# A change to a kernel

A Trainium2 kernel in raw Bass. Each change is traced through the code before it is run; then its result is given, and at the end why.

## The inputs

From the reference program:

~~~python
kernel_name = 'mk_hybrid_d1_jaxref_r8_d96b87'
~~~

The reference program's inputs, by name, type and shape:

~~~text
L0_attn_a_x: float32 [8, 256, 128]
L0_attn_a_Wq: float32 [128, 128]
L0_attn_a_gq: float32 [128]
L0_attn_a_bq: float32 [128]
L0_attn_a_mq: float32 [128]
L0_attn_a_vq: float32 [128]
L0_attn_a_Wk: float32 [128, 128]
L0_attn_a_gk: float32 [128]
L0_attn_a_bk: float32 [128]
L0_attn_a_mk: float32 [128]
L0_attn_a_vk: float32 [128]
L0_attn_a_Wv: float32 [128, 128]
L0_attn_a_gv: float32 [128]
L0_attn_a_bv: float32 [128]
L0_attn_a_mv: float32 [128]
L0_attn_a_vv: float32 [128]
L0_attn_a_Wo: float32 [128, 128]
L0_attn_a_bo: float32 [128]
L0_attn_b_Wq: float32 [16, 128, 64]
L0_attn_b_Wk: float32 [16, 128, 64]
L0_attn_b_Wv: float32 [16, 128, 64]
L0_attn_b_Wo: float32 [16, 64, 128]
L0_attn_b_bq: float32 [16, 64]
L0_attn_b_bk: float32 [16, 64]
L0_attn_b_bv: float32 [16, 64]
L0_attn_b_bo: float32 [128]
L0_ffn_w_gate: int32 [384, 128]
L0_ffn_w_up: int32 [384, 128]
L0_ffn_w_down: int32 [128, 384]
~~~

## The kernel

This version passes the check below.

~~~python
from contextlib import ExitStack
import concourse.bass as bass
from concourse import mybir
P = 128
ALU = mybir.AluOpType
ACT = mybir.ActivationFunctionType
F32 = mybir.dt.float32
F32R = mybir.dt.float32r
I32 = mybir.dt.int32
B, N, D = 8, 256, 128
H, A = 16, 64
F = 384
T = N // P
FC = F // P
U = H // 2
LAST = B * U
LAG = 2
SC = N + P
HALF = 512
HALVES = (slice(0, A), slice(A, P))
EPS = 1e-5
W_SCALE = 1.0 / 127.0
SCORE_SCALE = A ** -0.5
A_STDP, W_OFF, INV_TAU = 0.9, 0.9, 2.0
BIG = 1e30
HEADS = {
    "PE": {"qk": -1.278, "scores": 0.0, "transposes": 2.693, "sum": 3.069},
    "ACT": {"exp1": 0.39, "exp0": 0.465, "pt0": 2.199, "z": 2.767},
    "DVE": {"qk": -1.106, "mask": 0.271, "inverse": 1.471, "pt1": 2.768},
    "POOL": {"norm": 3.377},
}
JOBS = {
    "PE": {"lntA": -13.279, "qkv1": -11.912, "qkv0": -11.79, "qkv2": -11.621, "mean": -11.189, "vwo": -10.379, "aout": -8.824,
           "lntF": -7.173, "gF2": -6.912, "gF0": -6.231, "gF1": -5.901, "dnF": -4.868, "lntB": -2.081, "v1": -0.598, "v0": 2.174,
           "v2": 2.54, "v3": 5.174, "out1": 11.339, "out0": 11.606, "lntP": 15.151, "gP0": 15.974, "gP1": 17.023, "gP2": 19.248,
           "dnP": 22.701},
    "ACT": {"lntA": -13.676, "qkv1": -12.132, "qkv0": -12.082, "qkv2": -11.911, "dist": -11.122, "vwo": -9.804, "lntF": -7.757,
            "gF2": -7.358, "gF1": -6.484, "gF0": -5.949, "lntB": -2.593, "v1": -1.024, "v0": 1.872, "v2": 2.838, "v3": 5.325,
            "lntP": 14.668, "gP0": 15.543, "gP1": 17.278, "gP2": 19.168},
    "DVE": {"lnsA": -17.445, "lntA": -13.062, "mean": -11.026, "sign": -10.221, "aout": -8.363, "lnsF": -8.221, "lntF": -6.887,
            "gF2": -5.959, "gF1": -5.688, "gF0": -5.336, "dnF": -4.681, "lnsB": -4.289, "lntB": -1.706, "out1": 11.28, "out0": 11.876,
            "lnsP": 12.736, "lntP": 15.51, "gP0": 16.543, "gP1": 18.175, "gP2": 19.143, "dnP": 22.856},
    "POOL": {"lnsA": -13.523, "sv": -10.311, "stdp": -8.267, "lnsF": -6.527, "lnsB": -2.301, "bo": 8.947, "lnsP": 16.052},
}
ONCE = {
    "PE": {"bo": -7.196},
    "ACT": {"w0": -19.802, "w1": -17.798, "w3": -14.741, "w5": -10.773, "w2": -5.195, "w4": -4.286},
    "DVE": {"bv": -12.471, "bo": -6.68},
    "POOL": {"w0": -22.399, "w1": -12.777, "w2": -2.943, "w3": -1.872, "w4": 0.687, "w5": 2.435},
}
BANK = {"qk": 0, "lntA": 3, "qkv0": 0, "qkv1": 1, "qkv2": 3, "mean": 2, "vwo": 1, "aout": 2, "lntF": 2, "gF0": 2, "gF1": 3, "gF2": 1,
        "dnF": 2, "lntB": 2, "v0": 0, "v1": 1, "v2": 1, "v3": 3, "bo": 3, "out0": 1, "out1": 3, "lntP": 3, "gP0": 2, "gP1": 3, "gP2": 0,
        "dnP": 3}
EARLY = ("lnsA", "lntA", "qkv0", "qkv1", "qkv2", "sv", "mean", "dist", "sign", "stdp", "vwo", "aout", "lnsF", "lntF", "gF0", "gF1", "gF2", "dnF")
START = [0, 7.97, 16.07, 24.07, 32.01, 40.05, 48.03, 56.07]
def order(engine):
    steps = []
    for name, at in HEADS[engine].items():
        steps += [((m | 1 if name == "sum" else m) + at, name, m) for m in range(LAST)]
    for name, at in JOBS[engine].items():
        steps += [((START[b] if name in EARLY else U * b) + at, name, b) for b in range(B)]
    for name, at in ONCE[engine].items():
        steps.append((at, name, 0))
    return [(name, n) for _, name, n in sorted(steps)]
def bank_turns():
    turns, count = {}, [0] * 4
    for name, n in order("PE"):
        if name in BANK:
            count[BANK[name]] += 1
            turns[name, n] = count[BANK[name]]
    return turns
def build(nc, x_d, wa_d, ga_d, woa_d, boa_d, wqkv_d, wo_d, bqk_d, bv_d, bo_d, wg_d, wu_d, wd_d, out_d):
    x_view = x_d.rearrange("(t p) d -> p t d", p=P)
    out_view = out_d.rearrange("(t p) d -> p t d", p=P)
    turns = bank_turns()
    with ExitStack() as ctx:
        def sb(name, shape, dt=F32):
            return ctx.enter_context(nc.sbuf_tensor(name, shape, dt))
        def sem(name):
            return ctx.enter_context(nc.semaphore(name))
        wa = sb("wa", [P, 3, D])
        wa_hi, wa_lo = sb("wa_hi", [P, 3, D], F32R), sb("wa_lo", [P, 3, D], F32R)
        ga = sb("ga", [P, 4, 3])
        ga_scale, ga_bias, ga_rs, ga_tmp = sb("ga_scale", [P, 3]), sb("ga_bias", [P, 3]), sb("ga_rs", [P, 3]), sb("ga_tmp", [P, 3])
        woa, boa = sb("woa", [P, D]), sb("boa", [P, D])
        wqkv = sb("wqkv", [P, 3, H * A])
        wqkv_hi, wqkv_lo = sb("wqkv_hi", [P, 3, H * A], F32R), sb("wqkv_lo", [P, 3, H * A], F32R)
        wo, bqk, bv = sb("wo", [P, U, D]), sb("bqk", [P, U, 2]), sb("bv", [P, U])
        bo, bv_all, bo_all = sb("bo", [P, D]), sb("bv_all", [P, U, P]), sb("bo_all", [P, D])
        wg_i, wu_i, wd_i = sb("wg_i", [P, F], I32), sb("wu_i", [P, F], I32), sb("wd_i", [P, FC, D], I32)
        wg, wu, wd = sb("wg", [P, F], F32R), sb("wu", [P, F], F32R), sb("wd", [P, FC, D])
        ident = sb("ident", [P, P])
        mask = sb("mask", [P, N])
        mean_w = sb("mean_w", [P, P])
        minus_half = sb("minus_half", [P, T])
        warm = sb("warm", [P, 1])
        x = sb("x", [P, B * T, D])
        stats, mv, rstd, xn = ({k: sb(f"{n}_{k}", [P, T, w]) for k in "AFBP"} for n, w in (("stats", 6), ("mv", 2), ("rstd", 1), ("xn", D)))
        var = {k: sb(f"var_{k}", [P, T]) for k in "AFBP"}
        xt_hi, xt_lo = ({k: sb(f"{n}_{k}", [P, N], F32R) for k in "AFP"} for n in ("xt_hi", "xt_lo"))
        rt_hi, rt_lo = sb("rt_hi", [P, 2, N], F32R), sb("rt_lo", [P, 2, N], F32R)
        t_qkv = sb("t_qkv", [P, 3, N])
        sv, tq, ntk, vwo = sb("sv", [P, N]), sb("tq", [P, N]), sb("ntk", [P, T]), sb("vwo", [P, T, D])
        dist, expd, less, signed, stdp = (sb(n, [P, T, N]) for n in ("dist", "expd", "less", "signed", "stdp"))
        xb = sb("xb", [P, T, D])
        gate_t, gated, hid = ({k: sb(f"{n}_{k}", [P, FC, N]) for k in "FP"} for n in ("gate_t", "gated", "hid"))
        qk = sb("qk", [P, 3, 2, N])
        v = sb("v", [P, 2, T, H * A])
        neg_s = sb("neg_s", [P, 2, 2, SC])
        neg_max, row_sum, row_inv = sb("neg_max", [P, 4, 4]), sb("row_sum", [P, 4, 4]), sb("row_inv", [P, 4, 4])
        prob = sb("prob", [P, 3, 2, SC])
        prob_t = sb("prob_t", [P, 4, 2, SC])
        zt = sb("zt", [P, 2, U, N])
        bank = [ctx.enter_context(nc.psum_tensor(f"bank{i}", [P, 512], F32)) for i in range(8)]
        ring, z_ps, G = bank[0:3], bank[3], bank[4:8]
        ld_x = [sem(f"ld_x{b}") for b in range(B)]
        ld_o, ld_a, ld_f, ld_w, ld_b = (sem(n) for n in ("ld_o", "ld_a", "ld_f", "ld_w", "ld_b"))
        consts = sem("consts")
        consts_in = sem("consts_in")
        wa_ready, ga_v, ga_pow, ga_ready, wf_ready = sem("wa_ready"), sem("ga_v"), sem("ga_pow"), sem("ga_ready"), sem("wf_ready")
        w_hi, w_lo, bv_s = [sem(f"w_hi{i}") for i in range(6)], [sem(f"w_lo{i}") for i in range(6)], sem("bv_s")
        link_s, pool_link = sem("link"), sem("pool_link")
        var_s, rstd_s, xn_s = ({k: sem(f"{n}_{k}") for k in "AFBP"} for n in ("var_s", "rstd_s", "xn_s"))
        hi_s = {k: sem(f"hi_s_{k}") for k in "AFBP"}
        g_full, g_free = [sem(f"g_full{i}") for i in range(4)], [sem(f"g_free{i}") for i in range(4)]
        sv_s, less_s, dist_s, exp_s, sign_s, stdp_s, xb_s, xbo_s = (sem(n) for n in
            ("sv_s", "less_s", "dist_s", "exp_s", "sign_s", "stdp_s", "xb_s", "xbo_s"))
        gate_s = {k: [sem(f"gate_s_{k}{c}") for c in range(FC)] for k in "FP"}
        s_full, s_masked, p_inv, p_norm = sem("s_full"), sem("s_masked"), sem("p_inv"), sem("p_norm")
        p_exp = [sem("p_exp0"), sem("p_exp1")]
        pt_full, pt_sb_a, pt_sb_b, pv_done, z_sb = (sem(n) for n in ("pt_full", "pt_sb_a", "pt_sb_b", "pv_done", "z_sb"))
        stored = sem("stored")
        def full(eng, job, n):
            eng.wait_ge(g_full[BANK[job]], turns[job, n])
        def freed(eng, job, n):
            eng.wait_ge(g_free[BANK[job]], turns[job, n])
        def home(job):
            return G[BANK[job]], g_full[BANK[job]], g_free[BANK[job]]
        def s_bank(m, e):
            return ring[(4 * m + e) % 3]
        def t_bank(m, e):
            return ring[(4 * (m + LAG) + 2 + e) % 3]
        def queries(m, h):
            return prob_t[:, m % 4, :, :].rearrange("p e (j s) -> p (e j) s", s=P)[:, :, HALVES[h]]
        block = ctx.enter_context(nc.Block())
        @block.sync
        def _(sp):
            sp.dma_start(x[:, 0:T, :], x_view[:, 0:T, :]).then_inc(ld_x[0], 16)
            for dst, src in ((ga, ga_d), (wa, wa_d)):
                sp.dma_start(dst[:], src).then_inc(ld_a, 16)
            for dst, src in ((woa, woa_d), (boa, boa_d)):
                sp.dma_start(dst[:], src).then_inc(ld_o, 16)
            for dst, src in ((wg_i, wg_d), (wu_i, wu_d), (wd_i, wd_d)):
                sp.dma_start(dst[:], src).then_inc(ld_f, 16)
            for b in range(1, B):
                sp.dma_start(x[:, b * T:(b + 1) * T, :], x_view[:, b * T:(b + 1) * T, :]).then_inc(ld_x[b], 16)
            for dst, src in ((bqk, bqk_d), (wo, wo_d), (bv, bv_d), (bo, bo_d)):
                sp.dma_start(dst[:], src).then_inc(ld_b, 16)
            for b in range(B):
                freed(sp, "dnP", b)
                sp.dma_start(out_view[:, b * T:(b + 1) * T, :], x[:, b * T:(b + 1) * T, :]).then_inc(stored, 16)
            sp.wait_ge(stored, 16 * B)
        @block.tensor
        def _(pe):
            def split3(out, w_hi_ap, w_lo_ap, r_hi_ap, r_lo_ap):
                nc.tensor.matmul(out, w_hi_ap, r_hi_ap, start=True, stop=False)
                nc.tensor.matmul(out, w_lo_ap, r_hi_ap, start=False, stop=False)
                return nc.tensor.matmul(out, w_hi_ap, r_lo_ap, start=False, stop=True)
            def take(job, n):
                if turns[job, n] > 1:
                    pe.wait_ge(g_free[BANK[job]], turns[job, n] - 1)
            def side(job, b):
                out, done, _ = home(job)
                if job.startswith("lnt"):
                    k = job[3]
                    if job == "lntA" and b == 0:
                        pe.wait_ge(consts, 1)
                    pe.wait_ge(xn_s[k], b + 1)
                    take(job, b)
                    for j in range(T):
                        last = nc.tensor.transpose(out[:, j * P:(j + 1) * P], xn[k][:, j, :], ident[:])
                    last.then_inc(done, 1)
                elif job.startswith("qkv"):
                    w = int(job[3])
                    if b == 0:
                        pe.wait_ge(wa_ready, 1)
                    freed(pe, "lntA", b)
                    take(job, b)
                    split3(out[:, 0:N], wa_hi[:, w, :], wa_lo[:, w, :], xt_hi["A"][:], xt_lo["A"][:]).then_inc(done, 1)
                elif job == "mean":
                    freed(pe, "qkv0", b)
                    freed(pe, "qkv1", b)
                    take(job, b)
                    nc.tensor.matmul(out[:, 0:N], mean_w[:], t_qkv[:, 0, :], start=True, stop=True)
                    for j in range(T):
                        last = nc.tensor.matmul(out[:, N + j:N + j + 1], t_qkv[:, 1, j * P:(j + 1) * P], mean_w[:, 0:1], start=True, stop=True)
                    last.then_inc(done, 1)
                elif job == "vwo":
                    if b == 0:
                        pe.wait_ge(ld_o, 32)
                    pe.wait_ge(sv_s, b + 1)
                    take(job, b)
                    for j in range(T):
                        last = nc.tensor.matmul(out[:, j * D:(j + 1) * D], sv[:, j * P:(j + 1) * P], woa[:], start=True, stop=True)
                    last.then_inc(done, 1)
                elif job == "aout":
                    freed(pe, "vwo", b)
                    pe.wait_ge(stdp_s, b + 1)
                    take(job, b)
                    for q in range(T):
                        for k in range(T):
                            last = nc.tensor.matmul(out[:, q * D:(q + 1) * D], stdp[:, k, q * P:(q + 1) * P], vwo[:, k, :],
                                                    start=(k == 0), stop=(k == T - 1))
                    last.then_inc(done, 1)
                elif job[0] == "g":
                    k, c = job[1], int(job[2])
                    if b == 0:
                        pe.wait_ge(wf_ready, 1)
                    freed(pe, f"lnt{k}", b)
                    cs = slice(c * P, (c + 1) * P)
                    take(job, b)
                    for w, cols in ((wg, slice(0, N)), (wu, slice(N, 2 * N))):
                        nc.tensor.matmul(out[:, cols], w[:, cs], xt_hi[k][:], start=True, stop=False)
                        last = nc.tensor.matmul(out[:, cols], w[:, cs], xt_lo[k][:], start=False, stop=True)
                    last.then_inc(done, 1)
                elif job in ("dnF", "dnP"):
                    k = job[2]
                    for c in range(FC):
                        freed(pe, f"g{k}{c}", b)
                    take(job, b)
                    for j in range(T):
                        for c in range(FC):
                            last = nc.tensor.matmul(out[:, j * D:(j + 1) * D], hid[k][:, c, j * P:(j + 1) * P], wd[:, c, :],
                                                    start=(c == 0), stop=(c == FC - 1))
                    last.then_inc(done, 1)
                elif job == "bo":
                    pe.wait_ge(bv_s, 1)
                    take(job, b)
                    for u in range(U):
                        last = nc.tensor.matmul(out[:, 0:D], bv_all[:, u, :], wo[:, u, :], start=(u == 0), stop=(u == U - 1))
                    last.then_inc(done, 1)
                elif job in ("out0", "out1"):
                    j = int(job[3])
                    pe.wait_ge(z_sb, U // 2 * (b + 1))
                    take(job, b)
                    for u in range(U):
                        last = nc.tensor.matmul(out[:, 0:D], zt[:, b % 2, u, j * P:(j + 1) * P], wo[:, u, :], start=(u == 0), stop=(u == U - 1))
                    last.then_inc(done, 1)
                elif job[0] == "v":
                    g, j = divmod(int(job[1]), T)
                    freed(pe, "lntB", b)
                    if b == 0:
                        pe.wait_ge(w_lo[4 + g], 1)
                    take(job, b)
                    hs = slice(g * HALF, (g + 1) * HALF)
                    js = slice(j * P, (j + 1) * P)
                    split3(out[:], rt_hi[:, b % 2, js], rt_lo[:, b % 2, js], wqkv_hi[:, 2, hs], wqkv_lo[:, 2, hs]).then_inc(done, 1)
            def projections(m):
                b, u = divmod(m, U)
                W, done, _ = home("qk")
                if u == 0:
                    freed(pe, "lntB", b)
                if m in (0, U // 2):
                    pe.wait_ge(w_lo[m // (U // 2)], 1)
                    pe.wait_ge(w_lo[2 + m // (U // 2)], 1)
                take("qk", m)
                us = slice(u * P, (u + 1) * P)
                for w in range(2):
                    last = split3(W[:, w * N:(w + 1) * N], wqkv_hi[:, w, us], wqkv_lo[:, w, us], rt_hi[:, b % 2, :], rt_lo[:, b % 2, :])
                last.then_inc(done, 1)
            def scores(m):
                freed(pe, "qk", m)
                if m:
                    pe.wait_ge(s_masked, 2 * m)
                if m > LAG:
                    pe.wait_ge(pt_sb_a, m - LAG)
                r = m % 3
                for e, half in enumerate(HALVES):
                    nc.tensor.matmul(s_bank(m, e)[:, 0:P], qk[half, r, 0, 0:P], qk[half, r, 1, 0:P], start=True, stop=True)
                for e, half in enumerate(HALVES):
                    nc.tensor.matmul(s_bank(m, e)[:, P:SC], qk[half, r, 0, P:N], qk[half, r, 1, :], start=True, stop=True).then_inc(s_full, 1)
            def transposes(m):
                pe.wait_ge(p_norm, 2 * m + 2)
                if m:
                    pe.wait_ge(pt_sb_b, m)
                if m + LAG < LAST:
                    pe.wait_ge(s_masked, 2 * (m + LAG) + 1)
                for e in range(2):
                    for j in range(3):
                        for h, half in enumerate(HALVES):
                            at = (3 * e + j) * A
                            last = nc.tensor.transpose(t_bank(m, h)[:, at:at + A], prob[half, m % 3, e, j * P:(j + 1) * P], ident[half, half])
                            if e == 1 and j == 2:
                                last.then_inc(pt_full, 1)
            def weighted_sum(m):
                b, u = divmod(m, U)
                pe.wait_ge(pt_sb_a, m + 1)
                pe.wait_ge(pt_sb_b, m + 1)
                if u == 0:
                    freed(pe, "v0", b)
                    freed(pe, "v1", b)
                if u == U // 2:
                    freed(pe, "v2", b)
                    freed(pe, "v3", b)
                if m % 2 == 0 and m:
                    pe.wait_ge(z_sb, m // 2)
                t = m % 2 * N
                for k, cols in ((0, slice(0, N)), (1, slice(N, SC))):
                    for e, half in enumerate(HALVES):
                        h = 2 * u + e
                        last = nc.tensor.matmul(z_ps[half, t + k * P:t + N], v[:, b % 2, k, h * A:(h + 1) * A], prob_t[:, m % 4, e, cols],
                                                start=(k == 0), stop=(k == 1), skip_group_check=True)
                last.then_inc(pv_done, 1)
            steps = {"scores": scores, "transposes": transposes, "qk": projections, "sum": weighted_sum}
            for name, n in order("PE"):
                if name in steps:
                    steps[name](n)
                else:
                    side(name, n)
        @block.scalar
        def _(act):
            for w in range(3):
                act.dma_start(wqkv[:, w, :], wqkv_d[:, w, :]).then_inc(ld_w, 16)
            act.wait_ge(consts_in, 4)
            nc.scalar.activation(warm[:], minus_half[:, 0:1], ACT.Tanh)
            def side(job, b):
                if job.startswith("lnt"):
                    k = job[3]
                    full(act, job, b)
                    src = home(job)[0]
                    if k == "A" and b:
                        for w in range(3):
                            full(act, f"qkv{w}", b - 1)
                    if k in "FP" and b:
                        for c in range(FC):
                            full(act, f"g{k}{c}", b - 1)
                    if k == "B" and b >= 2:
                        for c in range(2 * T):
                            full(act, f"v{c}", b - 2)
                        full(act, "qk", U * (b - 1) - 1)
                    dst = rt_hi[:, b % 2, :] if k == "B" else xt_hi[k][:]
                    nc.scalar.activation(dst, src[:, 0:N], ACT.Copy).then_inc(hi_s[k], 1)
                elif job.startswith("qkv"):
                    w = int(job[3])
                    src, _, free = home(job)
                    if b == 0:
                        act.wait_ge(ga_ready, 1)
                    full(act, job, b)
                    if w < 2 and b:
                        full(act, "mean", b - 1)
                    if w == 2 and b:
                        act.wait_ge(sv_s, b)
                    nc.scalar.activation(t_qkv[:, w, :], src[:, 0:N], ACT.Tanh, bias=ga_bias[:, w:w + 1], scale=ga_scale[:, w:w + 1]).then_inc(free, 1)
                elif job == "vwo":
                    src, _, free = home(job)
                    full(act, job, b)
                    if b:
                        full(act, "aout", b - 1)
                    nc.scalar.activation(vwo[:], src[:, 0:N].rearrange("p (j d) -> p j d", d=D), ACT.Copy).then_inc(free, 1)
                elif job[0] == "g":
                    k, c = job[1], int(job[2])
                    full(act, job, b)
                    if b:
                        freed(act, f"g{k}{c}", b - 1)
                    nc.scalar.activation(gate_t[k][:, c, :], home(job)[0][:, 0:N], ACT.Tanh, scale=0.5 * W_SCALE).then_inc(gate_s[k][c], 1)
                elif job in ("v0", "v1", "v2", "v3"):
                    g, j = divmod(int(job[1]), T)
                    src, _, free = home(job)
                    full(act, job, b)
                    if b >= 2:
                        act.wait_ge(pv_done, U * (b - 1))
                    nc.scalar.activation(v[:, b % 2, j, g * HALF:(g + 1) * HALF], src[:], ACT.Copy).then_inc(free, 1)
                elif job[0] == "w" and job != "vwo":
                    i = int(job[1])
                    act.wait_ge(ld_w, 48)
                    ws = slice(i % 2 * HALF, (i % 2 + 1) * HALF)
                    nc.scalar.activation(wqkv_hi[:, i // 2, ws], wqkv[:, i // 2, ws], ACT.Copy).then_inc(w_hi[i], 1)
                elif job == "dist":
                    freed(act, "mean", b)
                    if b:
                        act.wait_ge(sign_s, b)
                    for j in range(T):
                        last = nc.scalar.activation(dist[:, j, :], tq[:], ACT.Abs, bias=ntk[:, j:j + 1])
                    last.then_inc(dist_s, 1)
                    act.wait_ge(dist_s, b + 1)
                    nc.scalar.activation(expd[:], dist[:], ACT.Exp, scale=-INV_TAU).then_inc(exp_s, 1)
            def exp(m, e):
                r, q = m % 3, m % 4
                act.wait_ge(s_masked, 2 * m + e + 1)
                if m >= 3:
                    act.wait_ge(pt_full, 2 * (m - 2))
                if m >= 4:
                    act.wait_ge(p_inv, m - 3)
                nc.scalar.activation(prob[:, r, e, 0:P], neg_s[:, m % 2, e, 0:P], ACT.Exp, bias=neg_max[:, q, 2 * e:2 * e + 1], scale=-1.0,
                                     accum_out=row_sum[:, q, 2 * e:2 * e + 1])
                nc.scalar.activation(prob[:, r, e, P:SC], neg_s[:, m % 2, e, P:SC], ACT.Exp, bias=neg_max[:, q, 2 * e + 1:2 * e + 2], scale=-1.0,
                                     accum_out=row_sum[:, q, 2 * e + 1:2 * e + 2]).then_inc(p_exp[e], 1)
            def pt_evac(m):
                act.wait_ge(pt_full, 2 * m + 1)
                if m >= 4:
                    act.wait_ge(pv_done, m - 3)
                nc.scalar.activation(queries(m, 0), t_bank(m, 0)[:, 0:SC].rearrange("p (k s) -> p k s", s=A), ACT.Copy).then_inc(pt_sb_a, 1)
            def z_evac(m):
                b, u = divmod(m, U)
                act.wait_ge(pv_done, m + 1)
                if b >= 2:
                    full(act, "out0", b - 2)
                    full(act, "out1", b - 2)
                nc.scalar.activation(zt[:, b % 2, u - 1:u + 1, :], z_ps[:].rearrange("p (u s) -> p u s", s=N), ACT.Copy).then_inc(z_sb, 1)
            for name, n in order("ACT"):
                if name in ("exp0", "exp1"):
                    exp(n, int(name[3]))
                elif name == "pt0":
                    pt_evac(n)
                elif name == "z":
                    if n % 2:
                        z_evac(n)
                else:
                    side(name, n)
        @block.vector
        def _(dve):
            links = [0]
            def link(ins):
                ins.then_inc(link_s, 1)
                links[0] += 1
                dve.wait_ge(link_s, links[0])
            def side(job, b):
                ts = slice(b * T, (b + 1) * T)
                if job.startswith("lns"):
                    k = job[3]
                    if k == "A":
                        dve.wait_ge(ld_x[b], 16)
                    elif k == "P":
                        freed(dve, "out0", b)
                        freed(dve, "out1", b)
                    else:
                        freed(dve, {"F": "aout", "B": "dnF"}[k], b)
                    for j in range(T):
                        last = nc.vector.bn_stats(stats[k][:, j, :], x[:, b * T + j, :])
                    link(last)
                    if b:
                        dve.wait_ge(xn_s[k], b)
                    for j in range(T):
                        last = nc.vector.bn_aggr(mv[k][:, j, :], stats[k][:, j, :])
                    link(last)
                    nc.vector.tensor_scalar(var[k][:], mv[k][:, :, 1], EPS, None, ALU.add).then_inc(var_s[k], 1)
                    if k == "A" and b == 0:
                        dve.wait_ge(ld_a, 32)
                        link(nc.vector.tensor_copy(wa_hi[:], wa[:]))
                        nc.vector.tensor_tensor(wa_lo[:], wa[:], wa_hi[:].bitcast(F32), ALU.subtract).then_inc(wa_ready, 1)
                        nc.vector.tensor_scalar(ga_tmp[:], ga[:, 3, :], EPS, None, ALU.add).then_inc(ga_v, 1)
                        dve.wait_ge(ga_pow, 1)
                        link(nc.vector.scalar_tensor_tensor(ga_scale[:], ga_rs[:], 2.0, ga[:, 0, :], ALU.mult, ALU.mult))
                        link(nc.vector.tensor_tensor(ga_tmp[:], ga[:, 2, :], ga_scale[:], ALU.mult))
                        link(nc.vector.scalar_tensor_tensor(ga_bias[:], ga[:, 1, :], 2.0, ga_tmp[:], ALU.mult, ALU.subtract))
                        nc.vector.tensor_scalar(ga_bias[:], ga_bias[:], -2.0, None, ALU.add).then_inc(ga_ready, 1)
                elif job == "mean":
                    src, _, free = home(job)
                    full(dve, job, b)
                    if b:
                        dve.wait_ge(exp_s, b)
                    nc.vector.tensor_scalar(tq[:], src[:, 0:N], 0.5, None, ALU.add)
                    nc.vector.tensor_scalar(ntk[:], src[:, N:N + T], 0.5, -1.0, ALU.add, ALU.mult).then_inc(free, 1)
                    freed(dve, job, b)
                    for j in range(T):
                        last = nc.vector.tensor_scalar(less[:, j, :], tq[:], ntk[:, j:j + 1], 0.0, ALU.add, ALU.is_lt)
                    last.then_inc(less_s, 1)
                    if b == 0:
                        dve.wait_ge(ld_f, 48)
                        nc.vector.tensor_copy(wg[:], wg_i[:])
                        nc.vector.tensor_copy(wu[:], wu_i[:])
                        nc.vector.tensor_copy(wd[:], wd_i[:]).then_inc(wf_ready, 1)
                elif job == "aout":
                    src, _, free = home(job)
                    full(dve, job, b)
                    dve.wait_ge(xb_s, b + 1)
                    nc.vector.tensor_tensor(x[:, ts, :], src[:, 0:N].rearrange("p (j d) -> p j d", d=D), xb[:], ALU.add).then_inc(free, 1)
                elif job in ("dnF", "dnP"):
                    src, _, free = home(job)
                    full(dve, job, b)
                    nc.vector.scalar_tensor_tensor(x[:, ts, :], src[:, 0:N].rearrange("p (j d) -> p j d", d=D), 0.5 * W_SCALE ** 3, x[:, ts, :],
                                                   ALU.mult, ALU.add).then_inc(free, 1)
                elif job in ("out0", "out1"):
                    j = b * T + int(job[3])
                    src, _, free = home(job)
                    full(dve, job, b)
                    dve.wait_ge(xbo_s, b + 1)
                    nc.vector.tensor_tensor(x[:, j, :], src[:, 0:D], x[:, j, :], ALU.add).then_inc(free, 1)
                elif job == "bv":
                    dve.wait_ge(ld_b, 64)
                    nc.vector.tensor_copy(bv_all[:], bv[:].unsqueeze(2).to_broadcast([P, U, P])).then_inc(bv_s, 1)
                elif job == "bo":
                    src, _, free = home(job)
                    full(dve, job, b)
                    nc.vector.tensor_tensor(bo_all[:], src[:, 0:D], bo[:], ALU.add).then_inc(free, 1)
                elif job.startswith("lnt"):
                    k = job[3]
                    src, _, free = home(job)
                    dve.wait_ge(hi_s[k], b + 1)
                    hi, lo = (rt_hi[:, b % 2, :], rt_lo[:, b % 2, :]) if k == "B" else (xt_hi[k][:], xt_lo[k][:])
                    nc.vector.tensor_tensor(lo, src[:, 0:N], hi.bitcast(F32), ALU.subtract).then_inc(free, 1)
                elif job[0] == "g":
                    k, c = job[1], int(job[2])
                    src, _, free = home(job)
                    dve.wait_ge(gate_s[k][c], b + 1)
                    link(nc.vector.scalar_tensor_tensor(gated[k][:, c, :], gate_t[k][:, c, :], 1.0, src[:, 0:N], ALU.add, ALU.mult))
                    if b:
                        full(dve, f"dn{k}", b - 1)
                    nc.vector.tensor_tensor(hid[k][:, c, :], gated[k][:, c, :], src[:, N:2 * N], ALU.mult).then_inc(free, 1)
                elif job == "sign":
                    dve.wait_ge(less_s, b + 1)
                    dve.wait_ge(exp_s, b + 1)
                    if b:
                        dve.wait_ge(stdp_s, b)
                    nc.vector.scalar_tensor_tensor(signed[:], less[:], -0.5, expd[:], ALU.add, ALU.mult).then_inc(sign_s, 1)
            def mask_max(m):
                q = m % 4
                for e in range(2):
                    S = s_bank(m, e)
                    dve.wait_ge(s_full, 2 * m + e + 1)
                    if m >= 2:
                        dve.wait_ge(p_exp[e], m - 1)
                    nc.vector.tensor_tensor_reduce(out=neg_s[:, m % 2, e, 0:P], in0=S[:, 0:P], in1=mask[:, P:N], scale=-SCORE_SCALE, scalar=3e38,
                                                   op0=ALU.add, op1=ALU.min, accum_out=neg_max[:, q, 2 * e:2 * e + 1])
                    nc.vector.tensor_tensor_reduce(out=neg_s[:, m % 2, e, P:SC], in0=S[:, P:SC], in1=mask[:], scale=-SCORE_SCALE, scalar=3e38,
                                                   op0=ALU.add, op1=ALU.min, accum_out=neg_max[:, q, 2 * e + 1:2 * e + 2]).then_inc(s_masked, 1)
            def pt_evac(m):
                dve.wait_ge(pt_full, 2 * m + 2)
                if m >= 4:
                    dve.wait_ge(pv_done, m - 3)
                nc.vector.tensor_copy(queries(m, 1), t_bank(m, 1)[:, 0:SC].rearrange("p (k s) -> p k s", s=A)).then_inc(pt_sb_b, 1)
            def inverse(m):
                dve.wait_ge(p_exp[0], m + 1)
                dve.wait_ge(p_exp[1], m + 1)
                if m >= 4:
                    dve.wait_ge(p_norm, 2 * (m - 3))
                nc.vector.reciprocal(row_inv[:, m % 4, :], row_sum[:, m % 4, :]).then_inc(p_inv, 1)
            def projected(m):
                u = m % U
                if m == 0:
                    dve.wait_ge(ld_b, 64)
                W, _, free = home("qk")
                full(dve, "qk", m)
                if m >= 3:
                    dve.wait_ge(s_full, 2 * (m - 2))
                nc.vector.tensor_tensor(qk[:, m % 3, :, :], W[:].rearrange("p (w s) -> p w s", s=N),
                                        bqk[:, u, :].unsqueeze(2).to_broadcast([P, 2, N]), ALU.add).then_inc(free, 1)
            steps = {"mask": mask_max, "inverse": inverse, "pt1": pt_evac, "qk": projected}
            for name, n in order("DVE"):
                if name == "mask" and n == 0:
                    dve.wait_ge(consts, 2)
                if name in steps:
                    steps[name](n)
                else:
                    side(name, n)
        @block.gpsimd
        def _(pool):
            nc.gpsimd.memset(ident[:], 0.0).then_inc(consts_in, 1)
            nc.gpsimd.memset(mask[:], 0.0).then_inc(consts_in, 1)
            nc.gpsimd.memset(mean_w[:], -0.5 / D).then_inc(consts_in, 1)
            nc.gpsimd.memset(minus_half[:], -0.5).then_inc(consts_in, 1)
            pool.wait_ge(consts_in, 4)
            nc.gpsimd.affine_select(out=ident[:], in_=ident[:], compare_op=ALU.not_equal, fill=1.0, base=0,
                                    pattern=[[-1, P]], channel_multiplier=1).then_inc(consts, 1)
            nc.gpsimd.affine_select(out=mask[:, P:N], in_=mask[:, P:N], compare_op=ALU.is_ge, fill=-BIG, base=0,
                                    pattern=[[-1, P]], channel_multiplier=1).then_inc(consts, 1)
            def side(job, b):
                ts = slice(b * T, (b + 1) * T)
                if job.startswith("lns"):
                    k = job[3]
                    pool.wait_ge(var_s[k], b + 1)
                    nc.gpsimd.tensor_tensor(rstd[k][:, :, 0], var[k][:], minus_half[:], ALU.pow).then_inc(rstd_s[k], 1)
                    pool.wait_ge(rstd_s[k], b + 1)
                    if b:
                        full(pool, f"lnt{k}", b - 1)
                    for j in range(T):
                        last = nc.gpsimd.tensor_scalar(xn[k][:, j, :], x[:, b * T + j, :], mv[k][:, j, 0:1], rstd[k][:, j, :], ALU.subtract, ALU.mult)
                    last.then_inc(xn_s[k], 1)
                    if k == "A" and b == 0:
                        pool.wait_ge(ga_v, 1)
                        nc.gpsimd.tensor_tensor(ga_rs[:], ga_tmp[:], minus_half[:, 0:1].to_broadcast([P, 3]), ALU.pow).then_inc(ga_pow, 1)
                    if k == "A":
                        if b == 0:
                            pool.wait_ge(ld_o, 32)
                        if b:
                            freed(pool, "aout", b - 1)
                        nc.gpsimd.tensor_tensor(xb[:], x[:, ts, :], boa[:].unsqueeze(1).to_broadcast([P, T, D]), ALU.add).then_inc(xb_s, 1)
                elif job == "bo":
                    if b == 0:
                        freed(pool, "bo", 0)
                    pool.wait_ge(xn_s["B"], b + 1)
                    nc.gpsimd.tensor_tensor(x[:, ts, :], x[:, ts, :], bo_all[:].unsqueeze(1).to_broadcast([P, T, D]), ALU.add).then_inc(xbo_s, 1)
                elif job == "sv":
                    freed(pool, "qkv2", b)
                    if b:
                        full(pool, "vwo", b - 1)
                    nc.gpsimd.tensor_scalar(sv[:], t_qkv[:, 2, :], 0.5, 0.5, ALU.mult, ALU.add).then_inc(sv_s, 1)
                elif job[0] == "w":
                    i = int(job[1])
                    pool.wait_ge(w_hi[i], 1)
                    ws = slice(i % 2 * HALF, (i % 2 + 1) * HALF)
                    nc.gpsimd.tensor_tensor(wqkv_lo[:, i // 2, ws], wqkv[:, i // 2, ws], wqkv_hi[:, i // 2, ws].bitcast(F32), ALU.subtract).then_inc(w_lo[i], 1)
                elif job == "stdp":
                    pool.wait_ge(sign_s, b + 1)
                    if b:
                        full(pool, "aout", b - 1)
                    nc.gpsimd.tensor_scalar(stdp[:], signed[:], 2.0 * A_STDP, W_OFF, ALU.mult, ALU.add).then_inc(stdp_s, 1)
            def normalise(m):
                pool.wait_ge(p_inv, m + 1)
                for j, cols in ((0, slice(0, P)), (1, slice(P, SC))):
                    pr = prob[:, m % 3, :, cols]
                    inv = row_inv[:, m % 4, j::2].unsqueeze(2).to_broadcast([P, 2, cols.stop - cols.start])
                    nc.gpsimd.tensor_tensor(pr, pr, inv, ALU.mult).then_inc(p_norm, 1)
            for name, n in order("POOL"):
                if name == "norm":
                    normalise(n)
                else:
                    side(name, n)
def kernel(**inputs):
    import numpy as np
    import concourse.bacc as bacc
    from concourse.bass_utils import run_bass_kernel_spmd
    a = {k.removeprefix("L0_"): np.asarray(v) for k, v in inputs.items()}
    x = a["attn_a_x"]
    def head_pairs(w):
        return w.reshape(H // 2, P, D).transpose(1, 0, 2)
    arrays = {
        "x": x.reshape(B * N, D),
        "wa": np.stack([a[f"attn_a_W{c}"] for c in "qkv"], 1),
        "ga": np.stack([np.stack([a[f"attn_a_{n}{c}"] for c in "qkv"], 1) for n in "gbmv"], 1),
        "woa": a["attn_a_Wo"],
        "boa": np.tile(a["attn_a_bo"][None, :], (P, 1)),
        "wqkv": np.stack([a[f"attn_b_W{c}"].transpose(1, 0, 2).reshape(D, H * A) for c in "qkv"], 1),
        "wo": head_pairs(a["attn_b_Wo"]),
        "bqk": np.stack([a[f"attn_b_b{c}"].reshape(H // 2, P).T for c in "qk"], 2),
        "bv": a["attn_b_bv"].reshape(H // 2, P).T,
        "bo": np.tile(a["attn_b_bo"][None, :], (P, 1)),
        "wg": a["ffn_w_gate"].T,
        "wu": a["ffn_w_up"].T,
        "wd": a["ffn_w_down"].T.reshape(FC, P, D).transpose(1, 0, 2),
    }
    arrays = {f"{k}_in": np.ascontiguousarray(v) for k, v in arrays.items()}
    nc = bacc.Bacc("TRN2", target_bir_lowering=False, num_devices=1)
    args = [nc.dram_tensor(k, v.shape, mybir.dt.from_np(v.dtype), kind="ExternalInput").ap() for k, v in arrays.items()]
    out = nc.dram_tensor("out", (B * N, D), F32, kind="ExternalOutput").ap()
    build(nc, *args, out)
    r = run_bass_kernel_spmd(nc, [arrays], core_ids=[0])
    return r.results[0]["out"].reshape(x.shape)
~~~

## The check

Each version is built for the chip and then run in the instruction-level simulator with its race detector on. The run must end, and the outputs must be finite and agree with the reference within bounds. A version can fail by a data race, a semaphore race, a deadlock, NaN or inf, wrong values, a read of memory that it has not written, or a refusal by the build. The simulator fills memory that was never written with NaN and refuses most reads of bytes that still belong to an earlier tile.

## Change 1, to the kernel above

~~~diff
--- before.py
+++ after.py
@@ -14,7 +14,6 @@
 FC = F // P
 U = H // 2
 LAST = B * U
-LAG = 2
 SC = N + P
 HALF = 512
 HALVES = (slice(0, A), slice(A, P))
@@ -24,39 +23,39 @@
 A_STDP, W_OFF, INV_TAU = 0.9, 0.9, 2.0
 BIG = 1e30
 HEADS = {
-    "PE": {"qk": -1.278, "scores": 0.0, "transposes": 2.693, "sum": 3.069},
-    "ACT": {"exp1": 0.39, "exp0": 0.465, "pt0": 2.199, "z": 2.767},
-    "DVE": {"qk": -1.106, "mask": 0.271, "inverse": 1.471, "pt1": 2.768},
-    "POOL": {"norm": 3.377},
+    "PE": {"qk": -1.313, "scores": 0.0, "transposes": 2.045, "sum": 3.01},
+    "ACT": {"exp1": 0.471, "exp0": 0.639, "pt0": 1.988, "sum": 2.727},
+    "DVE": {"qk": -0.869, "mask": 0.53, "inverse": 1.577, "pt1": 2.671},
+    "POOL": {"norm": 4.775},
 }
 JOBS = {
-    "PE": {"lntA": -13.279, "qkv1": -11.912, "qkv0": -11.79, "qkv2": -11.621, "mean": -11.189, "vwo": -10.379, "aout": -8.824,
-           "lntF": -7.173, "gF2": -6.912, "gF0": -6.231, "gF1": -5.901, "dnF": -4.868, "lntB": -2.081, "v1": -0.598, "v0": 2.174,
-           "v2": 2.54, "v3": 5.174, "out1": 11.339, "out0": 11.606, "lntP": 15.151, "gP0": 15.974, "gP1": 17.023, "gP2": 19.248,
-           "dnP": 22.701},
-    "ACT": {"lntA": -13.676, "qkv1": -12.132, "qkv0": -12.082, "qkv2": -11.911, "dist": -11.122, "vwo": -9.804, "lntF": -7.757,
-            "gF2": -7.358, "gF1": -6.484, "gF0": -5.949, "lntB": -2.593, "v1": -1.024, "v0": 1.872, "v2": 2.838, "v3": 5.325,
-            "lntP": 14.668, "gP0": 15.543, "gP1": 17.278, "gP2": 19.168},
-    "DVE": {"lnsA": -17.445, "lntA": -13.062, "mean": -11.026, "sign": -10.221, "aout": -8.363, "lnsF": -8.221, "lntF": -6.887,
-            "gF2": -5.959, "gF1": -5.688, "gF0": -5.336, "dnF": -4.681, "lnsB": -4.289, "lntB": -1.706, "out1": 11.28, "out0": 11.876,
-            "lnsP": 12.736, "lntP": 15.51, "gP0": 16.543, "gP1": 18.175, "gP2": 19.143, "dnP": 22.856},
-    "POOL": {"lnsA": -13.523, "sv": -10.311, "stdp": -8.267, "lnsF": -6.527, "lnsB": -2.301, "bo": 8.947, "lnsP": 16.052},
+    "PE": {"lntA": -12.819, "qkv1": -12.346, "qkv0": -12.265, "qkv2": -11.851, "mean": -11.409, "vwo": -9.793, "aout": -8.655,
+           "lntF": -7.39, "gF2": -6.579, "gF0": -6.203, "gF1": -5.735, "dnF": -4.449, "lntB": -2.145, "v1": -0.16, "v0": 0.319,
+           "v2": 2.718, "v3": 5.488, "out0": 11.402, "out1": 11.795, "lntP": 14.715, "gP2": 15.919, "gP0": 16.977, "gP1": 17.379,
+           "dnP": 22.188},
+    "ACT": {"lntA": -13.751, "qkv1": -12.882, "qkv0": -12.592, "qkv2": -11.567, "dist": -11.24, "vwo": -9.96, "lntF": -7.661,
+            "gF2": -7.261, "gF0": -6.126, "gF1": -6.126, "lntB": -2.587, "v1": -0.945, "v0": 0.141, "v2": 2.25, "v3": 5.22,
+            "lntP": 14.591, "gP2": 15.297, "gP0": 16.436, "gP1": 17.404},
+    "DVE": {"lnsA": -17.336, "lntA": -12.615, "mean": -10.996, "sign": -10.354, "aout": -8.201, "lnsF": -8.056, "lntF": -6.933,
+            "gF2": -6.128, "gF1": -5.189, "gF0": -4.682, "dnF": -4.272, "lnsB": -4.025, "lntB": -2.243, "out0": 11.941, "out1": 11.999,
+            "lnsP": 12.623, "lntP": 15.37, "gP2": 16.388, "gP0": 17.366, "gP1": 18.193, "dnP": 23.073},
+    "POOL": {"lnsA": -12.191, "sv": -7.951, "stdp": -6.381, "lnsF": -4.946, "lnsB": -1.068, "bo": 9.541, "lnsP": 16.209},
 }
 ONCE = {
-    "PE": {"bo": -7.196},
-    "ACT": {"w0": -19.802, "w1": -17.798, "w3": -14.741, "w5": -10.773, "w2": -5.195, "w4": -4.286},
-    "DVE": {"bv": -12.471, "bo": -6.68},
-    "POOL": {"w0": -22.399, "w1": -12.777, "w2": -2.943, "w3": -1.872, "w4": 0.687, "w5": 2.435},
+    "PE": {"bo": -8.324},
+    "ACT": {"w0": -18.328, "w1": -15.329, "w3": -13.411, "w4": -11.381, "w5": -9.462, "w2": -8.193},
+    "DVE": {"bv": -8.887, "bo": -3.165},
+    "POOL": {"w0": -22.179, "w1": -12.109, "w5": -4.077, "w2": -1.805, "w3": -0.176, "w4": 2.76},
 }
-BANK = {"qk": 0, "lntA": 3, "qkv0": 0, "qkv1": 1, "qkv2": 3, "mean": 2, "vwo": 1, "aout": 2, "lntF": 2, "gF0": 2, "gF1": 3, "gF2": 1,
-        "dnF": 2, "lntB": 2, "v0": 0, "v1": 1, "v2": 1, "v3": 3, "bo": 3, "out0": 1, "out1": 3, "lntP": 3, "gP0": 2, "gP1": 3, "gP2": 0,
-        "dnP": 3}
+BANK = {"qk": 0, "sum": 1, "lntA": 1, "qkv0": 3, "qkv1": 1, "qkv2": 2, "mean": 3, "vwo": 3, "aout": 2, "lntF": 3, "gF0": 2, "gF1": 3,
+        "gF2": 1, "dnF": 2, "lntB": 2, "v0": 2, "v1": 1, "v2": 1, "v3": 3, "bo": 0, "out0": 3, "out1": 2, "lntP": 3, "gP0": 1, "gP1": 3,
+        "gP2": 2, "dnP": 2}
 EARLY = ("lnsA", "lntA", "qkv0", "qkv1", "qkv2", "sv", "mean", "dist", "sign", "stdp", "vwo", "aout", "lnsF", "lntF", "gF0", "gF1", "gF2", "dnF")
-START = [0, 7.97, 16.07, 24.07, 32.01, 40.05, 48.03, 56.07]
+START = [0, 8.1, 16.07, 24.08, 32.07, 40.04, 48.03, 56.06]
 def order(engine):
     steps = []
     for name, at in HEADS[engine].items():
-        steps += [((m | 1 if name == "sum" else m) + at, name, m) for m in range(LAST)]
+        steps += [(m + at, name, m) for m in range(LAST) if name != "sum" or m % 2]
     for name, at in JOBS[engine].items():
         steps += [((START[b] if name in EARLY else U * b) + at, name, b) for b in range(B)]
     for name, at in ONCE[engine].items():
@@ -112,7 +111,7 @@
         prob_t = sb("prob_t", [P, 4, 2, SC])
         zt = sb("zt", [P, 2, U, N])
         bank = [ctx.enter_context(nc.psum_tensor(f"bank{i}", [P, 512], F32)) for i in range(8)]
-        ring, z_ps, G = bank[0:3], bank[3], bank[4:8]
+        s_banks, t_banks, G = bank[0:2], bank[2:4], bank[4:8]
         ld_x = [sem(f"ld_x{b}") for b in range(B)]
         ld_o, ld_a, ld_f, ld_w, ld_b = (sem(n) for n in ("ld_o", "ld_a", "ld_f", "ld_w", "ld_b"))
         consts = sem("consts")
@@ -128,7 +127,7 @@
         gate_s = {k: [sem(f"gate_s_{k}{c}") for c in range(FC)] for k in "FP"}
         s_full, s_masked, p_inv, p_norm = sem("s_full"), sem("s_masked"), sem("p_inv"), sem("p_norm")
         p_exp = [sem("p_exp0"), sem("p_exp1")]
-        pt_full, pt_sb_a, pt_sb_b, pv_done, z_sb = (sem(n) for n in ("pt_full", "pt_sb_a", "pt_sb_b", "pv_done", "z_sb"))
+        pt_full, pt_sb_a, pt_sb_b = (sem(n) for n in ("pt_full", "pt_sb_a", "pt_sb_b"))
         stored = sem("stored")
         def full(eng, job, n):
             eng.wait_ge(g_full[BANK[job]], turns[job, n])
@@ -136,10 +135,6 @@
             eng.wait_ge(g_free[BANK[job]], turns[job, n])
         def home(job):
             return G[BANK[job]], g_full[BANK[job]], g_free[BANK[job]]
-        def s_bank(m, e):
-            return ring[(4 * m + e) % 3]
-        def t_bank(m, e):
-            return ring[(4 * (m + LAG) + 2 + e) % 3]
         def queries(m, h):
             return prob_t[:, m % 4, :, :].rearrange("p e (j s) -> p (e j) s", s=P)[:, :, HALVES[h]]
         block = ctx.enter_context(nc.Block())
@@ -241,7 +236,7 @@
                     last.then_inc(done, 1)
                 elif job in ("out0", "out1"):
                     j = int(job[3])
-                    pe.wait_ge(z_sb, U // 2 * (b + 1))
+                    freed(pe, "sum", U * (b + 1) - 1)
                     take(job, b)
                     for u in range(U):
                         last = nc.tensor.matmul(out[:, 0:D], zt[:, b % 2, u, j * P:(j + 1) * P], wo[:, u, :], start=(u == 0), stop=(u == U - 1))
@@ -272,46 +267,44 @@
                 freed(pe, "qk", m)
                 if m:
                     pe.wait_ge(s_masked, 2 * m)
-                if m > LAG:
-                    pe.wait_ge(pt_sb_a, m - LAG)
                 r = m % 3
                 for e, half in enumerate(HALVES):
-                    nc.tensor.matmul(s_bank(m, e)[:, 0:P], qk[half, r, 0, 0:P], qk[half, r, 1, 0:P], start=True, stop=True)
+                    nc.tensor.matmul(s_banks[e][:, 0:P], qk[half, r, 0, 0:P], qk[half, r, 1, 0:P], start=True, stop=True)
                 for e, half in enumerate(HALVES):
-                    nc.tensor.matmul(s_bank(m, e)[:, P:SC], qk[half, r, 0, P:N], qk[half, r, 1, :], start=True, stop=True).then_inc(s_full, 1)
+                    nc.tensor.matmul(s_banks[e][:, P:SC], qk[half, r, 0, P:N], qk[half, r, 1, :], start=True, stop=True).then_inc(s_full, 1)
             def transposes(m):
                 pe.wait_ge(p_norm, 2 * m + 2)
                 if m:
+                    pe.wait_ge(pt_sb_a, m)
                     pe.wait_ge(pt_sb_b, m)
-                if m + LAG < LAST:
-                    pe.wait_ge(s_masked, 2 * (m + LAG) + 1)
                 for e in range(2):
                     for j in range(3):
                         for h, half in enumerate(HALVES):
                             at = (3 * e + j) * A
-                            last = nc.tensor.transpose(t_bank(m, h)[:, at:at + A], prob[half, m % 3, e, j * P:(j + 1) * P], ident[half, half])
+                            last = nc.tensor.transpose(t_banks[h][:, at:at + A], prob[half, m % 3, e, j * P:(j + 1) * P], ident[half, half])
                             if e == 1 and j == 2:
                                 last.then_inc(pt_full, 1)
-            def weighted_sum(m):
+            def weighted_sums(m):
                 b, u = divmod(m, U)
+                out, done, _ = home("sum")
                 pe.wait_ge(pt_sb_a, m + 1)
                 pe.wait_ge(pt_sb_b, m + 1)
-                if u == 0:
+                if u == 1:
                     freed(pe, "v0", b)
                     freed(pe, "v1", b)
-                if u == U // 2:
+                if u == U // 2 + 1:
                     freed(pe, "v2", b)
                     freed(pe, "v3", b)
-                if m % 2 == 0 and m:
-                    pe.wait_ge(z_sb, m // 2)
-                t = m % 2 * N
-                for k, cols in ((0, slice(0, N)), (1, slice(N, SC))):
-                    for e, half in enumerate(HALVES):
-                        h = 2 * u + e
-                        last = nc.tensor.matmul(z_ps[half, t + k * P:t + N], v[:, b % 2, k, h * A:(h + 1) * A], prob_t[:, m % 4, e, cols],
-                                                start=(k == 0), stop=(k == 1), skip_group_check=True)
-                last.then_inc(pv_done, 1)
-            steps = {"scores": scores, "transposes": transposes, "qk": projections, "sum": weighted_sum}
+                take("sum", m)
+                for i in (m - 1, m):
+                    t = i % 2 * N
+                    for k, cols in ((0, slice(0, N)), (1, slice(N, SC))):
+                        for e, half in enumerate(HALVES):
+                            h = 2 * (i % U) + e
+                            last = nc.tensor.matmul(out[half, t + k * P:t + N], v[:, b % 2, k, h * A:(h + 1) * A], prob_t[:, i % 4, e, cols],
+                                                    start=(k == 0), stop=(k == 1), skip_group_check=True)
+                last.then_inc(done, 1)
+            steps = {"scores": scores, "transposes": transposes, "qk": projections, "sum": weighted_sums}
             for name, n in order("PE"):
                 if name in steps:
                     steps[name](n)
@@ -368,7 +361,7 @@
                     src, _, free = home(job)
                     full(act, job, b)
                     if b >= 2:
-                        act.wait_ge(pv_done, U * (b - 1))
+                        full(act, "sum", U * (b - 1) - 1)
                     nc.scalar.activation(v[:, b % 2, j, g * HALF:(g + 1) * HALF], src[:], ACT.Copy).then_inc(free, 1)
                 elif job[0] == "w" and job != "vwo":
                     i = int(job[1])
@@ -398,23 +391,23 @@
             def pt_evac(m):
                 act.wait_ge(pt_full, 2 * m + 1)
                 if m >= 4:
-                    act.wait_ge(pv_done, m - 3)
-                nc.scalar.activation(queries(m, 0), t_bank(m, 0)[:, 0:SC].rearrange("p (k s) -> p k s", s=A), ACT.Copy).then_inc(pt_sb_a, 1)
+                    full(act, "sum", m - 4 | 1)
+                nc.scalar.activation(queries(m, 0), t_banks[0][:, 0:SC].rearrange("p (k s) -> p k s", s=A), ACT.Copy).then_inc(pt_sb_a, 1)
             def z_evac(m):
                 b, u = divmod(m, U)
-                act.wait_ge(pv_done, m + 1)
+                src, _, free = home("sum")
+                full(act, "sum", m)
                 if b >= 2:
                     full(act, "out0", b - 2)
                     full(act, "out1", b - 2)
-                nc.scalar.activation(zt[:, b % 2, u - 1:u + 1, :], z_ps[:].rearrange("p (u s) -> p u s", s=N), ACT.Copy).then_inc(z_sb, 1)
+                nc.scalar.activation(zt[:, b % 2, u - 1:u + 1, :], src[:].rearrange("p (u s) -> p u s", s=N), ACT.Copy).then_inc(free, 1)
             for name, n in order("ACT"):
                 if name in ("exp0", "exp1"):
                     exp(n, int(name[3]))
                 elif name == "pt0":
                     pt_evac(n)
-                elif name == "z":
-                    if n % 2:
-                        z_evac(n)
+                elif name == "sum":
+                    z_evac(n)
                 else:
                     side(name, n)
         @block.vector
@@ -516,7 +509,7 @@
             def mask_max(m):
                 q = m % 4
                 for e in range(2):
-                    S = s_bank(m, e)
+                    S = s_banks[e]
                     dve.wait_ge(s_full, 2 * m + e + 1)
                     if m >= 2:
                         dve.wait_ge(p_exp[e], m - 1)
@@ -527,8 +520,8 @@
             def pt_evac(m):
                 dve.wait_ge(pt_full, 2 * m + 2)
                 if m >= 4:
-                    dve.wait_ge(pv_done, m - 3)
-                nc.vector.tensor_copy(queries(m, 1), t_bank(m, 1)[:, 0:SC].rearrange("p (k s) -> p k s", s=A)).then_inc(pt_sb_b, 1)
+                    full(dve, "sum", m - 4 | 1)
+                nc.vector.tensor_copy(queries(m, 1), t_banks[1][:, 0:SC].rearrange("p (k s) -> p k s", s=A)).then_inc(pt_sb_b, 1)
             def inverse(m):
                 dve.wait_ge(p_exp[0], m + 1)
                 dve.wait_ge(p_exp[1], m + 1)
~~~

### Trace

1. Hunks in order.
 - `LAG` goes.
 - `HEADS`, `JOBS`, `ONCE`, `START` get new order keys, and `BANK` a new map with `"sum": 1`.
 - `order` emits `sum` for odd m only.
 - PSUM: `ring`/`z_ps` become `s_banks` (0,1) and `t_banks` (2,3); `G` stays 4 to 7.
 - `pv_done`, `z_sb`, `s_bank`, `t_bank` go.
 - `out0/out1` wait `freed(pe, "sum", U*(b+1)-1)`.
 - `scores` loses its `pt_sb_a` wait. `transposes` loses `s_masked` and gains `pt_sb_a >= m`.
 - `weighted_sums` does heads m-1 and m in one turn of the G bank.
 - The `v` evacuation, both `pt_evac` and `z_evac` wait on `sum` turns, and `mask_max` uses `s_banks[e]`.

2. Names and keys. `turns["sum", m]` exists for odd m only. The lookups are `U*(b+1)-1` (7, 15 … 63), `U*(b-1)-1` (7 … 47), `m - 4 | 1`, which parses as (m-4)|1 (m=4→1, 5→1, 6→3, 63→59), and `z_evac` at odd m. No KeyError. No printed line still uses a deleted name.

3. Score banks. `scores(m)` writes banks 0 and 1 after `s_masked >= 2m`, when both masks of m-1 have read. At m=0 there is nothing to wait for; at m=63 it waits 126. The removed `pt_sb_a` wait guarded the ring shared with the transposes, which no longer exists. The two row halves write different banks, as the Trainium skill's PSUM page demands of row tiles.

4. Transpose banks. `transposes(m)` writes banks 2 and 3, with row half h in bank h. It waits `pt_sb_a >= m` and `pt_sb_b >= m`, so both evacuations of m-1 are over. The `s_masked` wait only covered scores in the ring. Columns 0:384 are all written (six blocks of 64) and 0:SC is read. The Scalar read starts at 2m+1, when bank 2 is complete; matmuls complete in program order, so the first increment is half 0.

5. The sum turn. `take("sum", m)` waits until the previous user of G[1] is freed. Columns 0:256 take head pair m-1 and 256:512 take m. Does a later `start=True` damage an open group? It clears bits over the bank in its quadrants, but the m-1 groups have ended, and the two halves lie in different quadrants. Within i, k=1 accumulates on columns whose bit k=0 set. All 128×512 values are written before `z_evac` reads them.

6. `prob_t` has 4 slots. `pt_evac(4)` overwrites slot 0, read by sum(1), and it waits for sum(1). `pt_evac(5)` overwrites slot 1, also read by sum(1). For m=62 it waits for sum(59), which reads 58 and 59. Forward: sum(m) waits `pt_sb_* >= m+1`, which includes m-1.

7. `v` and `zt`. Sum(8b+1) waits for v0 and v1; sum(8b+5) covers u=4,5 and waits for v2 and v3. The first half of v serves u 0 to 3, so this is complete. The overwrite for b waits for sum(8(b-1)-1), the last reader of that parity. `out0(b)` waits for the turn of sum(8b+7) to be freed; turns are serial, so the three earlier evacuations are done too. `z_evac` for b>=2 waits for both outs of b-2.

8. Counters. Every turn on a G bank begins only after the previous free, so `g_full` and `g_free` rise one turn at a time and no foreign increment can meet a wait. Users with two readers (`lnt`, `g`) free on the last reader, which waits on `hi_s` or `gate_s`.

9. Can the new orders deadlock? Bank 1 in a middle period, PE keys modulo 8: gP0 .977, gF2 1.49, sum 2.01, v2 2.718, lntA 3.25, qkv1 3.72, sum 4.01, 6.01, v1 7.84, sum 8.01. ACT: .436, .809, 1.727, 2.25, 2.319, 3.188, 3.727, 5.727, 7.055, 7.727. The order is the same. At ACT sum 1.727, PE sum 2.01 needs gF2 freed by DVE at 1.942; ahead of that DVE has mask 1.53, inverse 1.577 and pt1 1.671, needing ACT exps up to .639 and PE up to 1.045. No cycle.

10. Bank 2 on PE: v0 .319, gF0 1.867, dnF 3.621, out1 3.795, qkv2 4.219, lntB 5.855, dnP 6.188, aout 7.415, gP2 7.919. Tight place: ACT v0 .141 waits for PE v0 .319, which waits for DVE gP2 .388. DVE before it (aout -.131, lnsF .014, qk .131) uses no later ACT step; gP2's gate is at ACT -.703. Likewise ACT gP2 7.297 waits for PE 7.919, then DVE aout 7.869; DVE ahead of that needs exp of 8b+6 (ACT 6.639). It closes.

11. Bank 3 on PE: lntF .68, gP1 1.379, gF1 2.335, out0 3.402, qkv0 3.805, mean 4.661, v3 5.488, vwo 6.277, lntP 6.715. ACT qkv0 3.478 waits for PE 3.805, which waits for DVE out0 3.941. DVE before that: mask 3.53 (exp of 8b+1), inverse 3.577 (exp0 of 8b+2, ACT 2.639), pt1 3.671, dnF 3.798. exp0 of 8b+3 at ACT 3.639 is needed by none of them. ACT's tie of gF0 and gF1 sorts by name, gF0 first, as on PE.

12. Pool: `norm` at m+4.775 against PE transposes at m+2.045. Jobs before norm(8b+5) at 9.775 include stdp 9.689 and bo 9.541; stdp needs DVE sign 5.716 and bo needs `xn_s["B"]`. DVE sign 5.716 needs no PE step as late as transposes(8b+5) at 7.045, so stdp closes no cycle. Prologue: PE v1 of b=0 at -.16 needs Pool w4 at 2.76, behind sv(1) .149 and stdp(1) 1.719. These need qkv2(1) (PE -3.751), mean(1) (-3.309) and DVE sign(1) at -2.254, all before. PE vwo(1) -1.693 and aout(1) -.555 need only those Pool steps. PE qk(0) -1.313 needs w0 and w2 (Pool -1.805), and norm(0) comes later.

13. Bank 0: `bo` at PE -8.324 needs DVE bv -8.887 and is freed by DVE bo -3.165 before qk(0), DVE -.869. Head chain: exp(m) waits for transposes(m-3), PE m-.955; mask(m) waits for exp(m-2); pt0(m) at ACT m+1.988 needs scores(m+2), hence mask(m+1), hence exp(m-1). All lie behind.

14. Weighing. No data, count or order fault was found. The riskiest new access is the pair sum in shared G[1] with `prob_t` reuse, closed by `take("sum", m)` and `full(act, "sum", m - 4 | 1)`. The residual doubt is a cycle somewhere in the many new order keys. The forecast is a pass.

Verdict before the run: it passes the check (chance of passing: 93 in 100).

### Result

The version passed the check. It also gave the right result on a Trainium2 chip.

## Why change 1 passed

A near version deadlocked:

~~~text
DeadlockException: Deadlock detected!
simulate(): machine quiescent with 14 timeline(s) still parked — deadlock:
  Core 0: PE waits for ACT, ACT waits for PE.
  Core 0: PE is stuck at I-424 (Matmult, kernel.py:158): g_free2 (Sem157) is 11 and must be >= 12. ACT I-3597 (Activation, kernel.py:343) would add 1, but comes 1 instruction after I-3596, where ACT is stuck; 60 more instructions would add to it.
  Core 0: ACT is stuck at I-3596 (EventSemaphore, just before kernel.py:343): g_full2 (Sem153) is 12 and must be >= 13. PE I-426 (Matmult, kernel.py:160) would add 1, but comes 2 instructions after I-424, where PE is stuck; 91 more instructions would add to it.
[cut]
~~~

From that version to this one:

~~~diff
--- before.py
+++ after.py
@@ -24,30 +24,33 @@
 BIG = 1e30
 HEADS = {
-    "PE": {"scores": 0.0, "transposes": 2.4, "qk": -1.5, "sum": 2.9},
-    "ACT": {"exp0": 0.1, "exp1": 0.5, "pt0": 2.4, "z": 2.95},
-    "DVE": {"mask": 0.1, "inverse": 1.0, "pt1": 2.4, "qk": -1.45},
-    "POOL": {"norm": 1.1},
+    "PE": {"qk": -1.313, "scores": 0.0, "transposes": 2.045, "sum": 3.01},
+    "ACT": {"exp1": 0.471, "exp0": 0.639, "pt0": 1.988, "sum": 2.727},
+    "DVE": {"qk": -0.869, "mask": 0.53, "inverse": 1.577, "pt1": 2.671},
+    "POOL": {"norm": 4.775},
 }
 JOBS = {
-    "PE": {"lntA": -11.8, "qkv0": -10.8, "qkv1": -10.4, "qkv2": -9.8, "mean": -9.4, "vwo": -8.4, "aout": -7.4, "lntF": -6.4, "gF0": -5.8,
-           "gF1": -5.4, "gF2": -4.8, "dnF": -4.4, "lntB": -3.4, "v0": -0.4, "v1": 0.2, "v2": 1.2, "v3": 3.2, "out0": 10.2, "out1": 11.2,
-           "lntP": 12.2, "gP0": 13.2, "gP1": 13.6, "gP2": 14.2, "dnP": 15.6},
-    "ACT": {"lntA": -11.7, "qkv0": -10.7, "qkv1": -10.3, "qkv2": -9.7, "dist": -8.7, "vwo": -8.3, "lntF": -6.3, "gF0": -5.7, "gF1": -5.3,
-            "gF2": -4.7, "lntB": -3.3, "v0": -0.3, "v1": 0.3, "v2": 1.3, "v3": 3.3, "lntP": 12.3, "gP0": 13.3, "gP1": 13.7, "gP2": 14.3},
-    "DVE": {"lnsA": -12.8, "lntA": -11.3, "mean": -9.3, "sign": -8.3, "aout": -7.3, "lnsF": -7.25, "lntF": -6.0, "gF0": -5.3, "gF1": -4.8,
-            "gF2": -4.3, "dnF": -4.0, "lnsB": -3.95, "lntB": -2.9, "out0": 10.3, "out1": 11.3, "lnsP": 11.35, "lntP": 12.6, "gP0": 13.6,
-            "gP1": 14.1, "gP2": 14.6, "dnP": 15.8},
-    "POOL": {"lnsA": -12.4, "sv": -9.2, "stdp": -7.9, "lnsF": -6.9, "lnsB": -3.5, "bo": -2.5, "lnsP": 11.6},
+    "PE": {"lntA": -12.819, "qkv1": -12.346, "qkv0": -12.265, "qkv2": -11.851, "mean": -11.409, "vwo": -9.793, "aout": -8.655,
+           "lntF": -7.39, "gF2": -6.579, "gF0": -6.203, "gF1": -5.735, "dnF": -4.449, "lntB": -2.145, "v1": -0.16, "v0": 0.319,
+           "v2": 2.718, "v3": 5.488, "out0": 11.402, "out1": 11.795, "lntP": 14.715, "gP2": 15.919, "gP0": 16.977, "gP1": 17.379,
+           "dnP": 22.188},
+    "ACT": {"lntA": -13.751, "qkv1": -12.882, "qkv0": -12.592, "qkv2": -11.567, "dist": -11.24, "vwo": -9.96, "lntF": -7.661,
+            "gF2": -7.261, "gF0": -6.126, "gF1": -6.126, "lntB": -2.587, "v1": -0.945, "v0": 0.141, "v2": 2.25, "v3": 5.22,
+            "lntP": 14.591, "gP2": 15.297, "gP0": 16.436, "gP1": 17.404},
+    "DVE": {"lnsA": -17.336, "lntA": -12.615, "mean": -10.996, "sign": -10.354, "aout": -8.201, "lnsF": -8.056, "lntF": -6.933,
+            "gF2": -6.128, "gF1": -5.189, "gF0": -4.682, "dnF": -4.272, "lnsB": -4.025, "lntB": -2.243, "out0": 11.941, "out1": 11.999,
+            "lnsP": 12.623, "lntP": 15.37, "gP2": 16.388, "gP0": 17.366, "gP1": 18.193, "dnP": 23.073},
+    "POOL": {"lnsA": -12.191, "sv": -7.951, "stdp": -6.381, "lnsF": -4.946, "lnsB": -1.068, "bo": 9.541, "lnsP": 16.209},
 }
 ONCE = {
-    "PE": {"bo": -2.6},
-    "ACT": {"w0": -11.0, "w2": -10.5, "w4": -9.0, "w1": -8.5, "w3": -7.5, "w5": -6.5},
-    "DVE": {"bv": -10.0, "bo": -2.4},
-    "POOL": {"w0": -10.9, "w2": -10.4, "w4": -8.9, "w1": -8.4, "w3": -7.4, "w5": -6.4},
+    "PE": {"bo": -8.324},
+    "ACT": {"w0": -18.328, "w1": -15.329, "w3": -13.411, "w4": -11.381, "w5": -9.462, "w2": -8.193},
+    "DVE": {"bv": -8.887, "bo": -3.165},
+    "POOL": {"w0": -22.179, "w1": -12.109, "w5": -4.077, "w2": -1.805, "w3": -0.176, "w4": 2.76},
 }
-BANK = {"qk": 0, "sum": 2, "lntA": 1, "qkv0": 2, "qkv1": 0, "qkv2": 1, "mean": 2, "vwo": 0, "aout": 2, "lntF": 1, "gF0": 2, "gF1": 0, "gF2": 1, "dnF": 2,
-        "lntB": 1, "v0": 0, "v1": 1, "v2": 2, "v3": 0, "bo": 0, "out0": 2, "out1": 0, "lntP": 1, "gP0": 2, "gP1": 0, "gP2": 1, "dnP": 2}
+BANK = {"qk": 0, "sum": 1, "lntA": 1, "qkv0": 3, "qkv1": 1, "qkv2": 2, "mean": 3, "vwo": 3, "aout": 2, "lntF": 3, "gF0": 2, "gF1": 3,
+        "gF2": 1, "dnF": 2, "lntB": 2, "v0": 2, "v1": 1, "v2": 1, "v3": 3, "bo": 0, "out0": 3, "out1": 2, "lntP": 3, "gP0": 1, "gP1": 3,
+        "gP2": 2, "dnP": 2}
 EARLY = ("lnsA", "lntA", "qkv0", "qkv1", "qkv2", "sv", "mean", "dist", "sign", "stdp", "vwo", "aout", "lnsF", "lntF", "gF0", "gF1", "gF2", "dnF")
-START = [0, 8, 16, 24, 32, 40, 48, 56]
+START = [0, 8.1, 16.07, 24.08, 32.07, 40.04, 48.03, 56.06]
 def order(engine):
     steps = []
~~~

The version holds because ACT's key for each pair sum reaches the branch that evacuates it. PE takes a turn with `take("sum", m)`, ACT has `"sum": 2.727` in `HEADS`, and `elif name == "sum":` calls `z_evac(n)`, whose `.then_inc(free, 1)` returns the bank.

The near version's ACT table had `"z": 2.95`. Its dispatch is not among the differing lines. With the printed one, `"z"` falls to ACT's `side`, where no branch matches, so nothing is issued.

In that version's bank 2, PE's turns 11, 12 and 13 are `dnF` (batch 1), `sum` (m=1) and `qkv0` (batch 2). PE needs `g_free2` at 12 for the first of `split3`'s three matmuls. ACT, at the `qkv0` activation, needs `g_full2` at 13, given by the third. An evacuation at key 3.95 would have preceded `qkv0` at 5.3.

The message's counts confirm this. PE has 9 jobs × 8 + 32 sums = 104 turns, leaving 91 after the 13th. The frees after I-3597 are 12 on ACT and 48 on DVE, exactly 60, so none of the sums' 32 frees exists.

The rule comes from the code: `take` waits for every earlier turn's free. Bank map and order keys also changed, but the counts place this fault in the missing evacuations.

The trace in hindsight. The forecast was right. Steps 5, 7 and 8 carried it with the turn protocol, and step 9 placed ACT's sum evacuation at 1.727, between `gF2` and `v2`, in PE's order. The trace used ACT's new `"sum"` key without noting that it replaces `"z"` and must match the `elif`. Step 2 looked for missing `turns` keys and deleted names, and a stale `"z"` would raise neither, so the decisive risk was closed only implicitly. Steps 9 to 13 sampled the order keys; the pass settles step 14's doubt about a cycle for this version in the simulator, and the chip run gave the right result.

To carry over. When a buffer moves into a shared turn counter and schedule steps are dispatched by name, check that each job that takes a turn has a table key on the freeing engine that reaches a branch with the free; a stale key can fall through silently.
